# Decoder stack: three attentions, gated mix, quantized and plain feed-forward

A Trainium2 kernel in raw Bass, and a series of changes to it. Each change is traced through the code, then its result is given.

Two lanes each handle one batch element per pass, and `LOOPS` = 8 passes cover the batch of 16. SP, PE, ACT, DVE and Pool each walk the same merged list `STEPS` inside a hardware loop, so a step has one place in the program order of every engine. Matmul results go through three PSUM ring tensors, which PE claims, from the fourth use of a pass on, by waiting on the semaphores in `last_reads` of the use three before, and through one `acc` tensor per lane for "pv" and "mixv". SBUF buffers such as `PB`, `YO` and `parts` are reused under several views within a pass. Semaphores that count upward over the passes, together with each engine's program order, order the accesses, and SP also loads `X` and `C`, restacks heads through DRAM, and stores `out`.

## The inputs

The reference program's inputs, by name, type and shape:

~~~text
x: float32 [16, 256, 256]
ctx_1024: float32 [16, 256, 256]
L0_attn_w_qkv: float32 [256, 768]
L0_attn_w_proj: float32 [256, 256]
L0_attn_b_proj: float32 [256]
L0_xattn_Wi_w: float32 [8, 768]
L0_xattn_Wi_b: float32 [8]
L0_xattn_Wf_w: float32 [8, 768]
L0_xattn_Wf_b: float32 [8]
L0_xattn_gn_w: float32 [256]
L0_xattn_gn_b: float32 [256]
L0_ffn_w_gate: float32 [1024, 256]
L0_ffn_w_up: float32 [1024, 256]
L0_ffn_w_down: float32 [256, 1024]
L1_attn_w_qkv: float32 [256, 768]
L1_attn_w_proj: float32 [256, 256]
L1_attn_b_proj: float32 [256]
L1_xattn_wq_w: float32 [256, 256]
L1_xattn_wq_b: float32 [256]
L1_xattn_wk_w: float32 [256, 256]
L1_xattn_wk_b: float32 [256]
L1_xattn_wv_w: float32 [256, 256]
L1_xattn_wv_b: float32 [256]
L1_xattn_proj_w: float32 [256, 256]
L1_xattn_proj_b: float32 [256]
L1_ffn_W1: float32 [256, 1024]
L1_ffn_b1: float32 [1024]
L1_ffn_W2: float32 [1024, 256]
L1_ffn_b2: float32 [256]
~~~

## The kernel

This version passes the check below. Parts that the changes do not touch are left out, as marked.

~~~python
from contextlib import ExitStack
import numpy as np
import concourse.bass as bass
from concourse import mybir
F32 = mybir.dt.float32
F16 = mybir.dt.float16
BF16 = mybir.dt.bfloat16
ALU = mybir.AluOpType
ACT = mybir.ActivationFunctionType
AX = mybir.AxisListType
P = 128
LANES = 2
BATCH, TOK, DIM = 16, 256, 256
TT = TOK // P
KT = DIM // P
HEADS, HD = 16, 16
MH, MHD = 8, 32
INTER = 1024
IT = INTER // P
PAIRS = HEADS // 2
SLOT = 32
LOOPS = BATCH // LANES
RING = 3
PBUF = 4
MAGIC = 1.5 * 2.0 ** 23
EPS = 1e-5
NEG = -1e30
ATTN, XT, NORMS = 3, 5, 6
def lane_steps(lane):
    out = []
    def add(weight, name, occ=0, unit=0):
        out.append((weight, (name, lane, occ, unit)))
# ... lines 33 to 72 left out
OFFSET = 14
def merged():
    keyed = []
    for lane in range(LANES):
        at = lane * OFFSET
        for n, (w, step) in enumerate(lane_steps(lane)):
            keyed.append((at, lane, n, step))
            at += w
    return [k[-1] for k in sorted(keyed, key=lambda k: k[:3])]
RING_USES = {"ctx": 1, "xT": 1, "max": 1, "negmax": 1, "exp": 1, "heads": 1, "oT": 1, "proj": 1, "gates": 2,
             "decay": 1, "mix": 1, "mixnorm": 1, "quant": 1, "gateup": 2, "hT": 1, "down": 1, "up1": 1, "down1": 1}
def ring_uses(name, occ):
    return (3, 2, 2)[occ] if name == "qkv" else RING_USES.get(name, 0)
def plan():
    steps, used = [], 0
    for step in merged():
        steps.append((*step, used))
        used += ring_uses(step[0], step[2])
    return steps, used
STEPS, USED = plan()
NORM_OF = (0, 3, 4)
ACC_AT, ACC_MIX, ACC_USES = (0, 8, 12), 4, 16
G_STEPS, N_STEPS, Q_STEPS, H_STEPS = 6, 13, 9, 7
N_POOL = 3 + 7 * LANES
N_DVE = 3 + 4 + 2 * PAIRS + 2 * KT + 13
HI_STEPS = 4
# ... lines 99 to 114 left out
C_ID, C_COS, C_SIN, C_FUT, C_SEL = 0, P, P + TOK, P + 2 * TOK, 2 * P + 2 * TOK
C_ONE = C_SEL + MH * P
C_ALL = C_ONE + TOK
def decoder_kernel(nc, x, ctx, consts, w_qkv0, w_proj0, w_gates, b_gates, w_gate, w_up, w_down,
                   w_qkv1, w_proj1, wq, wk, wv, wo, cols, rows, w1, w2, out):
    es = ExitStack()
    with es:
        def sb(name, shape, dt=F32):
            return es.enter_context(nc.sbuf_tensor(name, shape, dt))
        def sem(name):
            return es.enter_context(nc.semaphore(name))
        def lanes(name, shape, dt=F32):
            return [sb(f"{name}{i}", shape, dt) for i in range(LANES)]
        def lane_sem(name):
            return [sem(f"{name}{i}") for i in range(LANES)]
        W_qkv = [sb("W_qkv0", [P, KT, 3 * DIM]), sb("W_qkv1", [P, KT, 3 * DIM])]
        W_swap = sb("W_swap", [P, KT, 2 * DIM])
# ... lines 132 to 154 left out
        X = lanes("X", [P, TT, DIM])
        XB = lanes("XB", [P, TT, DIM])
        YO = lanes("YO", [P, 2, TT, DIM])
        Y = [v[:, 0] for v in YO]
        O = [v[:, 1] for v in YO]
        QM = [v[:, :, :, :].rearrange("p a t d -> p (a t d)").bitcast(F16).rearrange("p (h t) -> p h t", h=MH) for v in YO]
        C = lanes("C", [P, TT, DIM])
        XT_ = lanes("XT", [P, KT, TOK])
        CT = lanes("CT", [P, KT, TOK])
        parts = lanes("parts", [P, 2, 2, KT, TOK], F16)
        QS = lanes("QS", [P, HEADS, TOK], F16)
        KS = lanes("KS", [P, PAIRS, TOK], F16)
        VA = lanes("VA", [P, TT, HEADS, SLOT])
        VM = lanes("VM", [P, TT, MH, 64])
        PB = lanes("PB", [P, PBUF, 4 * TOK])
        U = lanes("U", [P, 4, TOK])
        OT = XT_
# ... lines 172 to 181 left out
        GT = lanes("GT", [P, TOK])
# ... lines 183 to 190 left out
        part_dram = [nc.dram_tensor(f"part_dram{i}", [2, 2, KT, P, TOK], F16, kind="Internal").ap() for i in range(LANES)]
        ctx_dram = [nc.dram_tensor(f"ctx_dram{i}", [2, KT, P, TOK], F16, kind="Internal").ap() for i in range(LANES)]
        xm_dram = [nc.dram_tensor(f"xm_dram{i}", [2, KT, P, TOK], F16, kind="Internal").ap() for i in range(LANES)]
        ring = [es.enter_context(nc.psum_tensor(f"ring{i}", [P, 1024], F32)) for i in range(RING)]
        acc = [es.enter_context(nc.psum_tensor(f"acc{i}", [P, 512], F32)) for i in range(LANES)]
        loaded = sem("loaded")
        set_pool = sem("set_pool")
        set_dve = sem("set_dve")
        set_pe = sem("set_pe")
        ring_full = [sem(f"ring_full{i}") for i in range(RING)]
        x_loaded, c_loaded, stored = lane_sem("x_loaded"), lane_sem("c_loaded"), lane_sem("stored")
        xt_ready, ct_ready = lane_sem("xt_ready"), lane_sem("ct_ready")
        ctx_hi, ctx_lo, ctx_out, ctx_stacked = (lane_sem(n) for n in ("ctx_hi", "ctx_lo", "ctx_out", "ctx_stacked"))
        xm_hi, xm_lo, xm_out, xm_stacked = (lane_sem(n) for n in ("xm_hi", "xm_lo", "xm_out", "xm_stacked"))
        vm_ready, xb_ready = lane_sem("vm_ready"), lane_sem("xb_ready")
        rot_a, rot_b, rot = lane_sem("rot_a"), lane_sem("rot_b"), lane_sem("rot")
        hi_ready, lo_ready, part_out, stacked = (lane_sem(n) for n in ("hi_ready", "lo_ready", "part_out", "stacked"))
        v_ready, max_done, nm_hi, nm_lo = (lane_sem(n) for n in ("v_ready", "max_done", "nm_hi", "nm_lo"))
        nmT_ready, nm_row = lane_sem("nmT_ready"), lane_sem("nm_row")
        exp_done, pv_done, u_ready, rs_ready = (lane_sem(n) for n in ("exp_done", "pv_done", "u_ready", "rs_ready"))
        o_ready, ot_ready = lane_sem("o_ready"), lane_sem("ot_ready")
        y_ready, stats, moments = lane_sem("y_ready"), lane_sem("stats"), lane_sem("moments")
        eps_added, rstd_ready, x_ready = lane_sem("eps_added"), lane_sem("rstd_ready"), lane_sem("x_ready")
        g_dve, g_copy, g_abs, g_exp, g_log, m3_ready, gt_ready = (
            lane_sem(n) for n in ("g_dve", "g_copy", "g_abs", "g_exp", "g_log", "m3_ready", "gt_ready"))
        at_ready, eneg_ready, d_ready, c_ready = (lane_sem(n) for n in ("at_ready", "eneg_ready", "d_ready", "c_ready"))
        n_dve, n_sq, n_eps, n_rstd = (lane_sem(n) for n in ("n_dve", "n_sq", "n_eps", "n_rstd"))
        q_dve, xq_ready, xqt_ready = lane_sem("q_dve"), lane_sem("xq_ready"), lane_sem("xqt_ready")
# ... lines 219 to 221 left out
        def flat(lane, at, n):
            return PB[lane][:, :, :].rearrange("p b n -> p (b n)")[:, at:at + n]
        G = [flat(L, 0, 8 * TOK)[0:MH].rearrange("p (n t) -> p n t", n=8) for L in range(LANES)]
        KM = [flat(L, 3072, 1024).bitcast(F16).rearrange("p (h t) -> p h t", h=MH) for L in range(LANES)]
        XQ = [o.rearrange("p t d -> p (t d)")[:, 0:256].bitcast(BF16).rearrange("p (t d) -> p t d", t=TT) for o in O]
        XQT = [v[:, 0].bitcast(BF16).rearrange("p (k t) -> p k t", k=KT) for v in XT_]
        HQ = [flat(L, 0, 4096).rearrange("p (t n) -> p t n", t=TT)[:, :, 1024:1536].bitcast(BF16) for L in range(LANES)]
        HQT = [v[:, :, :].rearrange("p g t -> p (g t)").bitcast(BF16).rearrange("p (i t) -> p i t", i=IT) for v in U]
        def rot_t(lane, n):
            return flat(lane, 1024 * n, 1024)
        def decay(lane, h):
            return flat(lane, 384 * h, 384)
        def hid(lane, t):
            return flat(lane, 2048 * t, INTER)
        def hid_r(lane, t):
            return flat(lane, 2048 * t + 1024, INTER)
        def hid1(lane, i):
            return flat(lane, TOK * i, TOK)
        def turns(n):
            return len(range(n % RING, USED, RING))
        def reads_of(name, L, occ, unit):
            rot = [(rot_a[L], 1, 1)], [(rot_b[L], 1, 1)]
            low = [(lo_ready[L], ATTN * HI_STEPS, (occ + 1) * HI_STEPS)]
            v = [(v_ready[L], ATTN, occ + 1)]
            return {
                "ctx": [[(ct_ready[L], 1, 1), (ctx_hi[L], 1, 1)]],
                "xT": [[(xt_ready[L], XT, occ + 1)] + [(xm_hi[L], 1, 1)] * (occ == 1)],
                "qkv": [*rot, v] if occ == 0 else [low, v],
                "max": [[(max_done[L], ATTN * PAIRS, occ * PAIRS + unit + 1)]],
                "negmax": [[(nmT_ready[L], ATTN, occ + 1)]],
                "exp": [[(exp_done[L], ATTN * PAIRS, occ * PAIRS + unit + 1)]],
                "heads": [[(o_ready[L], ATTN, occ + 1)]],
                "oT": [[(ot_ready[L], ATTN, occ + 1)]],
                "proj": [[(y_ready[L], NORMS * TT, (NORM_OF[min(occ, 2)] + 1) * TT)]],
                "gates": [[(g_copy[L], 2, 2)], [(eneg_ready[L], 1, 1)]],
                "decay": [[(d_ready[L], 2 * MH, 4 * unit + 4)]],
                "mix": [[(c_ready[L], MH // 2, unit + 1)]],
                "mixnorm": [[(n_dve[L], N_STEPS, 5)]],
                "quant": [[(xqt_ready[L], 1, 1)]],
                "gateup": [[(relu_done[L], TT, unit + 1)], [(h_mul[L], TT, unit + 1)]],
                "hT": [[(hqt_ready[L], TT, unit + 1)]],
                "down": [[(y_ready[L], NORMS * TT, 3 * TT)]],
                "up1": [[(h1_ready[L], IT, 4 * unit + 4)]],
                "down1": [[(y_ready[L], NORMS * TT, 6 * TT)]],
            }.get(name, [])
        last_reads = []
        for name, L, occ, unit, _ in STEPS:
            last_reads += reads_of(name, L, occ, unit)
        assert len(last_reads) == USED
        block = es.enter_context(nc.Block())
        N_LOAD = 27
        late = flat(1, 2048, C_ALL - C_FUT)
        c_future, c_sel, c_ones = late[:, 0:P], late[:, P:P + MH * P], late[96:P, P + MH * P:]
        @block.sync
        def _(sp):
            def kt_major(w):
                return w.rearrange("(k p) n -> p k n", p=P)
            loads = [(cst[:, :], consts[:, 0:C_FUT]), (late, consts[:, C_FUT:C_ALL]), (W_qkv[0][:, :, :], kt_major(w_qkv0)),
                     (W_qkv[1][:, :, :], kt_major(w_qkv1)), (W_g[:, :, :], kt_major(w_gates)),
                     (b_g[:, :], b_gates.rearrange("(a n) -> a n", a=1)),
                     (W_o[:, 0], kt_major(w_proj0)), (W_o[:, 1], kt_major(w_proj1)), (W_o[:, 2], kt_major(wo)),
                     (W_x[:, 0], kt_major(wq)), (W_x[:, 1], kt_major(wk)), (W_x[:, 2], kt_major(wv)),
                     (W_1[:, :, :], kt_major(w1)), (W_2[:, :, :], kt_major(w2)),
                     (flat(0, 0, 2048).rearrange("p (k n) -> p k n", k=KT), kt_major(w_gate)),
                     (flat(0, 2048, 2048).rearrange("p (k n) -> p k n", k=KT), kt_major(w_up)),
                     (flat(1, 0, 2048).rearrange("p (k n) -> p k n", k=IT), kt_major(w_down)),
                     (col_b[:, 0:KT], cols[0:DIM].rearrange("(k p) -> p k", p=P)),
                     (col_b[:, KT:2 * KT], cols[DIM:2 * DIM].rearrange("(k p) -> p k", p=P)),
                     (col_b[:, 2 * KT:], cols[2 * DIM:].rearrange("(k p) -> p k", p=P))]
            loads += [(row_b[:, n, :], rows[n:n + 1, :].to_broadcast([P, DIM])) for n in range(7)]
            assert len(loads) == N_LOAD
            with nc.allow_non_contiguous_dma(reason="columns of biases, once"):
                for dst, src in loads:
                    sp.dma_start(dst, src).then_inc(loaded, 16)
            sp.wait_ge(loaded, 16 * N_LOAD)
            sp.wait_ge(set_pool, N_POOL)
            sp.wait_ge(set_dve, N_DVE)
            for L in range(LANES):
                sp.sem_inc(stored[L], 16)
            with sp.Fori(0, LOOPS) as it:
                for name, L, occ, unit, use in STEPS:
                    if name == "ctx":
                        sp.wait_ge(stored[L], it * 16 + 16)
                        row = (it * LANES + L) * TOK
                        sp.dma_start(X[L][:, :, :], x[bass.ds(row, TOK), :].rearrange("(t p) d -> p t d", p=P))\
                          .then_inc(x_loaded[L], 16)
                        sp.dma_start(C[L][:, :, :], ctx[bass.ds(row, TOK), :].rearrange("(t p) d -> p t d", p=P))\
                          .then_inc(c_loaded[L], 16)
                        sp.wait_ge(ctx_hi[L], it + 1)
                        sp.dma_start(ctx_dram[L][0].rearrange("k p t -> p k t"), parts[L][:, 0, 1]).then_inc(ctx_out[L], 16)
                        sp.wait_ge(ctx_lo[L], it + 1)
                        sp.dma_start(ctx_dram[L][1].rearrange("k p t -> p k t"), parts[L][:, 1, 1]).then_inc(ctx_out[L], 16)
                    if name == "xT" and occ == 1:
                        sp.wait_ge(xm_hi[L], it + 1)
                        sp.wait_ge(ctx_out[L], it * 32 + 32)
                        for slot, part in enumerate((0, 1, 0, 1)):
                            src = ctx_dram[L][part].rearrange("k p t -> (k p) t").rearrange("(h r) t -> r h t", r=MHD)
                            sp.dma_start(KM[L][SLOT * slot:SLOT * slot + SLOT, :, :], src).then_inc(ctx_stacked[L], 16)
                        sp.dma_start(xm_dram[L][0].rearrange("k p t -> p k t"), parts[L][:, 0, 0]).then_inc(xm_out[L], 16)
                        sp.wait_ge(xm_lo[L], it + 1)
                        sp.dma_start(xm_dram[L][1].rearrange("k p t -> p k t"), parts[L][:, 1, 0]).then_inc(xm_out[L], 16)
                        sp.wait_ge(xm_out[L], it * 32 + 32)
                        for slot, part in enumerate((0, 0, 1, 1)):
                            src = xm_dram[L][part].rearrange("k p t -> (k p) t").rearrange("(h r) t -> r h t", r=MHD)
                            sp.dma_start(QM[L][SLOT * slot:SLOT * slot + SLOT, :, :], src).then_inc(xm_stacked[L], 16)
                    if name == "qkv":
                        n = it * ATTN + occ
                        sp.wait_ge(hi_ready[L], n * HI_STEPS + HI_STEPS)
                        sp.dma_start(part_dram[L][0].rearrange("a k p t -> p a k t"), parts[L][:, 0]).then_inc(part_out[L], 16)
                        sp.wait_ge(lo_ready[L], n * HI_STEPS + HI_STEPS)
                        sp.dma_start(part_dram[L][1].rearrange("a k p t -> p a k t"), parts[L][:, 1]).then_inc(part_out[L], 16)
                        sp.wait_ge(part_out[L], n * 32 + 32)
                        for slot, part in enumerate((0, 1, 0)):
                            src = part_dram[L][part, 1].rearrange("k p t -> (k p) t").rearrange("(h r) t -> r h t", r=SLOT)
                            sp.dma_start(KS[L][SLOT * slot:SLOT * slot + SLOT, :, :], src).then_inc(stacked[L], 16)
                        for slot, part in enumerate((0, 0, 1)):
                            for odd in range(2):
                                src = part_dram[L][part, 0].rearrange("k p t -> (k p) t")\
                                    .rearrange("(h two r) t -> two r h t", two=2, r=HD)[odd]
                                at = SLOT * slot + HD * odd
                                sp.dma_start(QS[L][at:at + HD, odd::2, :], src).then_inc(stacked[L], 16)
                    if name == "negmax":
                        n = it * ATTN + occ
                        sp.wait_ge(nmT_ready[L], n + 1)
                        for part in range(2):
                            sp.dma_start(QS[L][96 + part:97 + part, :, :], nmT[L][HEADS * part:HEADS * part + HEADS, :])\
                              .then_inc(nm_row[L], 16)
                    if name == "down1":
                        row = (it * LANES + L) * TOK
                        sp.wait_ge(x_ready[L], (it * NORMS + NORMS) * TT)
                        sp.dma_start(out[bass.ds(row, TOK), :].rearrange("(t p) d -> p t d", p=P), X[L][:, :, :])\
                          .then_inc(stored[L], 16)
            for L in range(LANES):
                sp.wait_ge(stored[L], 16 * LOOPS + 16)
        @block.tensor
        def _(pe):
            def claim(it, n):
                if n >= RING:
                    for done, per_pass, count in last_reads[n - RING]:
                        pe.wait_ge(done, it * per_pass + count)
                return ring[n % RING]
            def filled(ins, n):
                ins.then_inc(ring_full[n % RING], 1)
            def turn_x(src, bank):
                for k in range(KT):
                    for t in range(TT):
                        ins = pe.transpose(bank[:, k * TOK + t * P:k * TOK + t * P + P], src[:, t, k * P:(k + 1) * P], ident)
                return ins
            def rows_out(bank, at, w, c0, xt):
                for m in range(KT):
                    for k in range(KT):
                        ins = pe.matmul(bank[:, at + m * TOK:at + (m + 1) * TOK], w[:, k, c0 + m * P:c0 + (m + 1) * P],
                                        xt[:, k, :], start=(k == 0), stop=(k == KT - 1))
                return ins
            def tokens_out(bank, xt, w, n=KT):
                for t in range(TT):
                    for k in range(n):
                        ins = pe.matmul(bank[:, t * DIM:(t + 1) * DIM], xt(k)[:, t * P:(t + 1) * P], w[:, k],
                                        start=(k == 0), stop=(k == n - 1))
                return ins
            pe.wait_ge(set_pool, 1)
            pe.wait_ge(set_dve, 3)
            pe.matmul(ring[0][:, 0:3], ones_sq[:, :], w_scale[:, :, 0], start=True, stop=True).then_inc(set_pe, 1)
            pe.wait_ge(set_pool, N_POOL)
            pe.wait_ge(set_dve, N_DVE)
            with pe.Fori(0, LOOPS) as it:
                for name, L, occ, unit, n in STEPS:
                    if name == "ctx":
                        b = claim(it, n)
                        pe.wait_ge(c_loaded[L], it * 16 + 16)
                        filled(turn_x(C[L], b), n)
                    elif name == "xT":
                        b = claim(it, n)
                        if occ == 0:
# ... lines 396 to 399 left out
                    elif name == "qkv":
                        b = claim(it, n)
                        pe.wait_ge(xt_ready[L], it * XT + (1, 3, 4)[occ])
                        w = W_qkv[min(occ, 1)]
                        if occ == 2:
                            pe.wait_ge(ct_ready[L], it + 1)
                            rows_out(b, 0, W_x[:, 0], 0, XT_[L])
                            filled(rows_out(b, 512, W_x[:, 1], 0, CT[L]), n)
# ... lines 408 to 434 left out
                        for t in range(TT):
                            ins = pe.transpose(b[0:32, t * P:(t + 1) * P],
                                               nm2[L][:, t].rearrange("p a h -> p (a h)"), ident16[:, :])
                        filled(ins, n)
                    elif name == "exp":
                        b = claim(it, n)
                        if unit == 0:
                            pe.wait_ge(nm_row[L], (it * ATTN + occ) * 32 + 32)
                        for j in range(2):
                            for t in range(TT):
                                ins = pe.matmul(b[:, j * 512 + t * TOK:j * 512 + (t + 1) * TOK],
                                                KS[L][:, unit, t * P:(t + 1) * P], QS[L][:, 2 * unit + j, :],
                                                start=True, stop=True)
                        filled(ins, n)
                    elif name == "pv":
                        pe.wait_ge(exp_done[L], (it * ATTN + occ) * PAIRS + 2 * unit + 2)
                        if unit == 0:
                            pe.wait_ge(v_ready[L], it * ATTN + occ + 1)
                        if unit:
                            pe.wait_ge(u_ready[L], it * ACC_USES + ACC_AT[occ] + unit)
                        for t in range(TT):
                            for j in range(4):
                                src = PB[L][:, (2 * unit + j // 2) % PBUF, :]
                                at = (j % 2) * 512 + t * TOK
                                ins = pe.matmul(acc[L][SLOT * j:SLOT * j + SLOT, 0:TOK],
                                                VA[L][:, t, 4 * unit + j, :], src[:, at:at + TOK],
                                                start=(t == 0), stop=(t == TT - 1))
                        ins.then_inc(pv_done[L], 1)
                    elif name == "heads" or name == "mixnorm":
                        b = claim(it, n)
                        pe.wait_ge(u_ready[L], it * ACC_USES + (ACC_AT[occ] if name == "heads" else ACC_MIX) + 4)
                        for t in range(TT):
                            for g in range(4):
                                ins = pe.transpose(b[:, t * 512 + g * P:t * 512 + (g + 1) * P],
                                                   U[L][:, g, t * P:(t + 1) * P], ident)
                        filled(ins, n)
                    elif name == "oT":
                        b = claim(it, n)
                        pe.wait_ge(o_ready[L], it * ATTN + occ + 1)
                        filled(turn_x(O[L], b), n)
                    elif name == "proj":
                        b = claim(it, n)
                        pe.wait_ge(ot_ready[L], it * ATTN + occ + 1)
                        filled(tokens_out(b, lambda k: OT[L][:, k, :], W_o[:, occ]), n)
                    elif name == "gates":
                        b = claim(it, n)
                        pe.wait_ge(xt_ready[L], it * XT + 2)
                        pe.wait_ge(ct_ready[L], it + 1)
                        pe.matmul(b[0:40, 0:TOK], b_g[:, :], ones[0:1, :], start=True, stop=False)
                        for k in range(6):
# ... lines 485 to 514 left out
                    elif name == "mixv":
                        pe.wait_ge(c_ready[L], it * 4 + unit + 1)
                        pe.wait_ge(vm_ready[L], it + 1)
                        pe.wait_ge(u_ready[L], it * ACC_USES + ACC_MIX + unit)
                        for j in range(2):
                            pe.matmul(acc[L][64 * j:64 * j + 64, 0:TOK], VM[L][:, 0, 2 * unit + j, :],
# ... lines 521 to 552 left out
                    elif name == "up1":
                        b = claim(it, n)
                        pe.wait_ge(xt_ready[L], it * XT + 5)
                        for m in range(4):
                            for k in range(KT):
# ... lines 558 to 569 left out
        def _(act):
            def full(it, n):
                act.wait_ge(ring_full[n % RING], it * turns(n) + n // RING + 1)
                return ring[n % RING]
            act.wait_ge(set_pool, N_POOL)
            act.wait_ge(set_dve, N_DVE)
            with act.Fori(0, LOOPS) as it:
                for name, L, occ, unit, n in STEPS:
                    if name == "ctx":
                        b = full(it, n)
                        act.activation(parts[L][:, 0, 1].rearrange("p k t -> p (k t)"), b[:, 0:512], ACT.Copy)\
                           .then_inc(ctx_hi[L], 1)
                        act.activation(CT[L][:, :, :].rearrange("p k t -> p (k t)"), b[:, 0:512], ACT.Copy)\
                           .then_inc(ct_ready[L], 1)
                        act.activation(VM[L][:, :, :, 0:MHD].rearrange("p t h d -> p (t h) d"),
                                       C[L][:, :, :].rearrange("p t (h d) -> p (t h) d", d=MHD), ACT.Copy)\
                           .then_inc(vm_ready[L], 1)
                    elif name == "xT":
                        b = full(it, n)
                        if occ == 1:
                            act.activation(parts[L][:, 0, 0].rearrange("p k t -> p (k t)"), b[:, 0:512], ACT.Copy)\
                               .then_inc(xm_hi[L], 1)
                        ins = act.activation(XT_[L][:, :, :].rearrange("p k t -> p (k t)"), b[:, 0:512], ACT.Copy)
                        ins.then_inc(xt_ready[L], 1)
                    elif name == "qkv":
                        hi = parts[L][:, 0].rearrange("p a k t -> p (a k t)")
# ... lines 596 to 616 left out
                    elif name == "exp":
                        b = full(it, n)
                        if unit >= PBUF:
                            act.wait_ge(pv_done[L], it * ACC_USES + ACC_AT[occ] + (unit - PBUF) // 2 + 1)
                        act.activation(PB[L][:, unit % PBUF, :], b[:, :], ACT.Exp, scale=HD ** -0.5)\
                           .then_inc(exp_done[L], 1)
                    elif name in ("pv", "mixv"):
                        k = (ACC_AT[occ] if name == "pv" else ACC_MIX) + unit
                        act.wait_ge(pv_done[L], it * ACC_USES + k + 1)
                        act.activation(U[L][:, unit, :], acc[L][:, 0:TOK], ACT.Copy)\
                           .then_inc(u_ready[L], 1)
                    elif name == "oT":
                        b = full(it, n)
                        act.activation(OT[L][:, :, :].rearrange("p k t -> p (k t)"), b[:, 0:512], ACT.Copy)\
                           .then_inc(ot_ready[L], 1)
                    elif name == "gates":
                        b = full(it, n)
                        act.activation(G[L][:, 0, :], b[32:40, 0:TOK], ACT.Copy).then_inc(g_copy[L], 1)
                        act.activation(G[L][:, 5, :], b[0:8, 0:TOK], ACT.Copy).then_inc(g_copy[L], 1)
                        act.wait_ge(g_copy[L], it * 2 + 1)
                        act.activation(G[L][:, 1, :], G[L][:, 0, :], ACT.Abs).then_inc(g_abs[L], 1)
                        act.wait_ge(g_abs[L], it + 1)
                        act.activation(G[L][:, 2, :], G[L][:, 1, :], ACT.Exp, scale=-1.0).then_inc(g_exp[L], 1)
                        act.wait_ge(g_exp[L], it + 1)
# ... lines 641 to 643 left out
                        act.activation(eneg[L][:, :, :], b[:, 0:TOK].rearrange("p (t c) -> p t c", t=TT)[:, :, 32:40],
                                       ACT.Exp, scale=-1.0).then_inc(eneg_ready[L], 1)
                    elif name == "decay":
                        b = full(it, n)
                        act.wait_ge(at_ready[L], it + 1)
                        for j in range(2):
                            h = 2 * unit + j
                            D = decay(L, h)
# ... lines 652 to 676 left out
        def _(dve):
            def full(it, n):
                dve.wait_ge(ring_full[n % RING], it * turns(n) + n // RING + 1)
                return ring[n % RING]
            def setup(ins):
                ins.then_inc(set_dve, 1)
# ... lines 683 to 716 left out
            assert n + 13 == N_DVE
            dve.wait_ge(set_pool, N_POOL)
            dve.wait_ge(set_dve, N_DVE)
            def layer_norm(it, L, norm):
# ... lines 721 to 724 left out
                for t in range(TT):
                    dve.wait_ge(set_pool, N_POOL)
                    dve.wait_ge(stats[L], k * TT + t + 1)
                    dve.bn_aggr(mv[L][:, t], st[L][:, t]).then_inc(moments[L], 1)
# ... lines 729 to 734 left out
            def flat2(a):
                return a.rearrange("p a b -> p (a b)")
            with dve.Fori(0, LOOPS) as it:
                for name, L, occ, unit, n in STEPS:
                    if name == "ctx":
                        dve.wait_ge(ctx_hi[L], it + 1)
                        dve.wait_ge(ct_ready[L], it + 1)
                        dve.tensor_tensor(flat2(parts[L][:, 1, 1]), flat2(CT[L][:, :, :]), flat2(parts[L][:, 0, 1]), ALU.subtract)\
                           .then_inc(ctx_lo[L], 1)
                    elif name == "xT" and occ == 1:
                        dve.wait_ge(xm_hi[L], it + 1)
                        dve.wait_ge(xt_ready[L], it * XT + 2)
                        dve.tensor_tensor(flat2(parts[L][:, 1, 0]), flat2(XT_[L][:, :, :]), flat2(parts[L][:, 0, 0]), ALU.subtract)\
                           .then_inc(xm_lo[L], 1)
                    elif name == "qkv":
                        hi = parts[L][:, 0].rearrange("p a k t -> p (a k t)")
# ... lines 751 to 806 left out
                    elif name == "gates":
                        Gl = G[L]
                        g = it * G_STEPS
                        def step(ins):
                            ins.then_inc(g_dve[L], 1)
                        dve.wait_ge(g_copy[L], it * 2 + 2)
                        dve.wait_ge(g_log[L], it + 1)
                        step(dve.scalar_tensor_tensor(out=Gl[:, 4, :], in0=Gl[:, 0, :], scalar=0.0, in1=Gl[:, 3, :],
                                                      op0=ALU.min, op1=ALU.subtract))
                        dve.wait_ge(g_dve[L], g + 1)
                        step(dve.tensor_tensor_scan(Gl[:, 6, :], ones[:, :], Gl[:, 4, :], 0.0, ALU.mult, ALU.add))
                        dve.wait_ge(g_dve[L], g + 2)
                        dve.tensor_tensor(GT[L][0:MH, :], Gl[:, 5, :], Gl[:, 6, :], ALU.subtract).then_inc(gt_ready[L], 1)
                        dve.wait_ge(gt_ready[L], it * 2 + 1)
                        step(dve.tensor_tensor_scan(Gl[:, 7, :], GT[L][0:MH, :], GT[L][0:MH, :], NEG, ALU.max, ALU.max))
                        dve.wait_ge(g_dve[L], g + 3)
                        dve.tensor_tensor(GT[L][32:32 + MH, :], Gl[:, 6, :], Gl[:, 7, :], ALU.add).then_inc(gt_ready[L], 1)
                        dve.tensor_copy(M3[L][0:MH, :], Gl[:, 7, :]).then_inc(m3_ready[L], 1)
                        dve.wait_ge(m3_ready[L], it * 3 + 1)
                        step(dve.tensor_tensor(Gl[:, 0, :], Gl[:, 7, :], M3[L][0:MH, :], ALU.subtract))
                        dve.wait_ge(g_dve[L], g + 4)
                        step(dve.tensor_copy(Mm[L][:, :], Gl[:, 0, :]))
                        dve.wait_ge(g_dve[L], g + 5)
                        dve.tensor_copy(M3[L][32:32 + MH, :], Mm[L][:, :]).then_inc(m3_ready[L], 1)
                        step(dve.tensor_tensor(Gl[:, 1, :], Gl[:, 0, :], Mm[L][:, :], ALU.subtract))
                        dve.wait_ge(g_dve[L], g + 6)
                        dve.tensor_copy(M3[L][64:64 + MH, :], Gl[:, 1, :]).then_inc(m3_ready[L], 1)
                        b = full(it, n + 1)
                        dve.tensor_copy(aT[L][:, :, :], b[:, 0:TOK].rearrange("p (t c) -> p t c", t=TT)[:, :, 0:MH])\
                           .then_inc(at_ready[L], 1)
                    elif name == "mix":
                        b = full(it, n)
                        dve.wait_ge(d_ready[L], it * 2 * MH + 4 * unit + 4)
                        D = flat(L, 768 * unit, 768).rearrange("p (j n) -> p j n", j=2)
# ... lines 841 to 844 left out
                    elif name == "mixnorm":
# ... lines 846 to 848 left out
                        def wide(a):
                            return a[:, :].rearrange("p (h d) -> p h d", d=1).to_broadcast([P, heads, MHD])
                        def by_head(a):
                            return a.rearrange("p t (h d) -> p (t h) d", d=MHD)
                        def step(ins):
                            ins.then_inc(n_dve[L], 1)
                        dve.wait_ge(eneg_ready[L], it + 1)
                        step(dve.scalar_tensor_tensor(out=den[L][:, :], in0=b[:, :, MHD], scalar=-1.0,
                                                      in1=eneg[L][:, :, :].rearrange("p t h -> p (t h)"),
# ... lines 858 to 889 left out
                        def step(ins):
                            ins.then_inc(q_dve[L], 1)
# ... lines 892 to 918 left out
                        def step(ins):
                            ins.then_inc(h_dve[L], 1)
# ... lines 921 to 948 left out
        def _(pool):
            def setup(ins):
                ins.then_inc(set_pool, 1)
            setup(pool.memset(ones_sq[:, :], 1.0))
            setup(pool.memset(half[:, :], -0.5))
            setup(pool.memset(ones[:, :], 1.0))
            for L in range(LANES):
                setup(pool.memset(QS[L][:, :, :], 0.0))
                setup(pool.memset(M3[L][:, :], 0.0))
                setup(pool.memset(GT[L][:, :], 0.0))
                setup(pool.memset(VA[L][:, :, :, :], 0.0))
                setup(pool.memset(VM[L][:, :, :, :], 0.0))
            pool.wait_ge(set_pool, 3 + 5 * LANES)
            for L in range(LANES):
                setup(pool.memset(VA[L][:, :, :, HD:HD + 1], 1.0))
                setup(pool.memset(VM[L][:, :, :, MHD:MHD + 1], 1.0))
            assert 3 + 7 * LANES == N_POOL
            pool.wait_ge(set_pool, N_POOL)
            pool.wait_ge(set_dve, N_DVE)
            def residual(it, L, at, norms, bias):
                if norms:
                    pool.wait_ge(x_ready[L], (it * NORMS + norms) * TT)
                else:
                    pool.wait_ge(x_loaded[L], it * 16 + 16)
                pool.tensor_tensor(XB[L][:, :, :], X[L][:, :, :], row_b[:, bias:bias + 1, :].to_broadcast([P, TT, DIM]),
                                   ALU.add).then_inc(xb_ready[L], 1)
            def inverse_root(it, L, norm):
                k = it * NORMS + norm
                pool.wait_ge(eps_added[L], k + 1)
                pool.tensor_tensor(rstd[L][:, :], ve[L][:, :], half[:, 0:TT], ALU.pow).then_inc(rstd_ready[L], 1)
            with pool.Fori(0, LOOPS) as it:
                for name, L, occ, unit, n in STEPS:
                    if name == "qkv":
                        if occ == 0:
                            pool.wait_ge(rot_a[L], it + 1)
                            pool.wait_ge(rot_b[L], it + 1)
                            pool.tensor_tensor(rot_t(L, 2), rot_t(L, 0), rot_t(L, 1), ALU.add).then_inc(rot[L], 1)
                        residual(it, L, occ, NORM_OF[occ], (0, 2, 3)[occ])
                    elif name == "gates":
                        residual(it, L, 0, 1, 1)
                    elif name == "up1" and unit == 0:
                        residual(it, L, 0, 5, 4)
                    elif name in ("proj", "down", "down1"):
                        inverse_root(it, L, {"proj": NORM_OF[occ], "down": 2, "down1": 5}[name])
                    elif name == "mixnorm":
                        pool.wait_ge(n_dve[L], it * N_STEPS + 11)
                        pool.tensor_tensor(vr[L][:, :], vr[L][:, :], half[:, 0:TT * MH], ALU.pow).then_inc(n_rstd[L], 1)
                        inverse_root(it, L, 1)
def kernel(**inputs):
# ... lines 998 to 1002 left out
    def cont(v):
        return _np.ascontiguousarray(v)
# ... lines 1005 to 1022 left out
    args = {n: nc.dram_tensor(f"in_{n}", v.shape, _mybir.dt.from_np(v.dtype), kind="ExternalInput").ap()
            for n, v in arrays.items()}
    args["out"] = nc.dram_tensor("out_0", (BATCH * TOK, DIM), _mybir.dt.float32, kind="ExternalOutput").ap()
# ... lines 1026 to 1029 left out
~~~

## The check

Each version is built for the chip and then run in the instruction-level simulator with its race detector on. The run must end, and the outputs must be finite and agree with the reference within bounds. A version can fail by a data race (a PSUM bank conflict among them), a semaphore race, a deadlock, NaN or inf, wrong values, a read of memory that it has not written, or a refusal by the build. The simulator fills memory that was never written with NaN and refuses most reads of bytes that still belong to an earlier tile.

## Change 1, to the kernel above

This one passes the check and is taken as given; a later change starts from it.

~~~diff
--- before.py
+++ after.py
@@ -296,12 +296,10 @@
             sp.wait_ge(loaded, 16 * N_LOAD)
             sp.wait_ge(set_pool, N_POOL)
             sp.wait_ge(set_dve, N_DVE)
-            for L in range(LANES):
-                sp.sem_inc(stored[L], 16)
             with sp.Fori(0, LOOPS) as it:
                 for name, L, occ, unit, use in STEPS:
                     if name == "ctx":
-                        sp.wait_ge(stored[L], it * 16 + 16)
+                        sp.wait_ge(stored[L], it * 16)
                         row = (it * LANES + L) * TOK
                         sp.dma_start(X[L][:, :, :], x[bass.ds(row, TOK), :].rearrange("(t p) d -> p t d", p=P))\
                           .then_inc(x_loaded[L], 16)
@@ -352,7 +350,7 @@
                         sp.dma_start(out[bass.ds(row, TOK), :].rearrange("(t p) d -> p t d", p=P), X[L][:, :, :])\
                           .then_inc(stored[L], 16)
             for L in range(LANES):
-                sp.wait_ge(stored[L], 16 * LOOPS + 16)
+                sp.wait_ge(stored[L], 16 * LOOPS)
         @block.tensor
         def _(pe):
             def claim(it, n):
~~~

## Change 2, to the kernel above

~~~diff
--- before.py
+++ after.py
@@ -450,8 +450,7 @@
                         pe.wait_ge(exp_done[L], (it * ATTN + occ) * PAIRS + 2 * unit + 2)
                         if unit == 0:
                             pe.wait_ge(v_ready[L], it * ATTN + occ + 1)
-                        if unit:
-                            pe.wait_ge(u_ready[L], it * ACC_USES + ACC_AT[occ] + unit)
+                        pe.wait_ge(u_ready[L], it * ACC_USES + ACC_AT[occ] + unit)
                         for t in range(TT):
                             for j in range(4):
                                 src = PB[L][:, (2 * unit + j // 2) % PBUF, :]
~~~

The change makes the PE wait on `u_ready` in every "pv" step, `unit` 0 included, where it had waited only for later units. Two things are to be checked: whether ACT can reach `it * ACC_USES + ACC_AT[occ]` on `u_ready[L]` without needing the matmuls behind that wait, and whether that count matches the copies of `acc[L]` into `U[L]` made before that step.

ACT raises `u_ready[L]` once for each copy from `acc[L]` to `U[L]`, in the "pv" and "mixv" steps. The copy at place `k` of a pass waits for `pv_done[L]` at `it * ACC_USES + k + 1`, which the matmuls of its own step raise. The new wait needs copies up to place `ACC_AT[occ]` - 1, hence `pv_done[L]` at `it * 16 + ACC_AT[occ]`. The matmuls behind the wait raise it to one more than that. PE's own "mixnorm" or "heads" step before it has already waited for the same count, since each asks for four past its start, so no circle closes.

A "pv" group takes heads `4 * unit + j`, so 16 heads make 4 groups. "mixv" takes `2 * unit + j`, so `MH` = 8 heads make 4 more. Three attentions and the mix give 16, which is `ACC_USES`. `ACC_AT` = (0, 8, 12) and `ACC_MIX` = 4 place them at 0-3, 8-11, 12-15 and 4-7. At `unit` 0 the copies already due in the pass are 0, 8 or 12, exactly the count awaited. In pass 0 the first value is 0 and is met at once.

Verdict: it passes the check.

Result: the version passed the check.

## Change 3, to the kernel above

~~~diff
--- before.py
+++ after.py
@@ -237,6 +237,8 @@
             return flat(lane, 2048 * t + 1024, INTER)
         def hid1(lane, i):
             return flat(lane, TOK * i, TOK)
+        def plain(eng):
+            eng.wait_ge(set_pool, N_POOL)
         def turns(n):
             return len(range(n % RING, USED, RING))
         def reads_of(name, L, occ, unit):
@@ -244,8 +246,8 @@
             low = [(lo_ready[L], ATTN * HI_STEPS, (occ + 1) * HI_STEPS)]
             v = [(v_ready[L], ATTN, occ + 1)]
             return {
-                "ctx": [[(ct_ready[L], 1, 1), (ctx_hi[L], 1, 1)]],
-                "xT": [[(xt_ready[L], XT, occ + 1)] + [(xm_hi[L], 1, 1)] * (occ == 1)],
+                "ctx": [[(ct_ready[L], 1, 1), (ctx_lo[L], 1, 1)]],
+                "xT": [[(xt_ready[L], XT, occ + 1)] + [(xm_lo[L], 1, 1)] * (occ == 1)],
                 "qkv": [*rot, v] if occ == 0 else [low, v],
                 "max": [[(max_done[L], ATTN * PAIRS, occ * PAIRS + unit + 1)]],
                 "negmax": [[(nmT_ready[L], ATTN, occ + 1)]],
@@ -253,7 +255,7 @@
                 "heads": [[(o_ready[L], ATTN, occ + 1)]],
                 "oT": [[(ot_ready[L], ATTN, occ + 1)]],
                 "proj": [[(y_ready[L], NORMS * TT, (NORM_OF[min(occ, 2)] + 1) * TT)]],
-                "gates": [[(g_copy[L], 2, 2)], [(eneg_ready[L], 1, 1)]],
+                "gates": [[(g_dve[L], G_STEPS, 2), (g_abs[L], 1, 1)], [(eneg_ready[L], 1, 1)]],
                 "decay": [[(d_ready[L], 2 * MH, 4 * unit + 4)]],
                 "mix": [[(c_ready[L], MH // 2, unit + 1)]],
                 "mixnorm": [[(n_dve[L], N_STEPS, 5)]],
~~~

The change releases the ring banks of "ctx", "xT" and the first "gates" use on `ctx_lo`, `xm_lo`, `g_dve` and `g_abs`, and adds an uncalled helper `plain`. Two things are to be checked: whether `g_dve` at 2 and `g_abs` at 1 per pass imply both `g_copy` reads are complete, and whether DVE and ACT reach every new count without needing a PE step behind the `claim`.

ACT reads the first "gates" bank in two copies, `b[32:40, 0:TOK]` and `b[0:8, 0:TOK]`, each raising `g_copy[L]` by 1. DVE's first `step` there follows `dve.wait_ge(g_copy[L], it * 2 + 2)`, and its second waits for `g_dve[L]` at `g + 1`. Count 2 of the six per pass thus stands after both reads; `g_abs` adds only that the Abs ran. Likewise `ctx_lo` is raised by a subtract that waited for `ctx_hi` and `ct_ready`, and `xm_lo` by one that waited for `xm_hi` and `xt_ready`. Each new condition contains the old one.

A `claim` of use `n` waits for the readers of use `n - RING`, three back. "gates" takes two uses, so the claim that needs its first bank lies in a later step. DVE's `ctx_lo` and `xm_lo` need only ACT's copies from the filled bank. `g_dve` at 2 needs `g_copy` and `g_log`, whose chain starts with Abs and Exp on `G[L]`. The steps that raise these counts stand before the claim's step in `STEPS`, and none needs a fill behind the claim. Every use still has one entry, so the assert on `USED` holds, and `plain` is never called.

Verdict: it passes the check.

Result: the version passed the check.

## Change 4, on top of change 1

This one passes the check and is taken as given; some later changes start from it.

~~~diff
--- before.py
+++ after.py
@@ -448,8 +448,7 @@
                         pe.wait_ge(exp_done[L], (it * ATTN + occ) * PAIRS + 2 * unit + 2)
                         if unit == 0:
                             pe.wait_ge(v_ready[L], it * ATTN + occ + 1)
-                        if unit:
-                            pe.wait_ge(u_ready[L], it * ACC_USES + ACC_AT[occ] + unit)
+                        pe.wait_ge(u_ready[L], it * ACC_USES + ACC_AT[occ] + unit)
                         for t in range(TT):
                             for j in range(4):
                                 src = PB[L][:, (2 * unit + j // 2) % PBUF, :]
~~~

## Change 5, on top of change 4

~~~diff
--- before.py
+++ after.py
@@ -296,6 +296,8 @@
             sp.wait_ge(loaded, 16 * N_LOAD)
             sp.wait_ge(set_pool, N_POOL)
             sp.wait_ge(set_dve, N_DVE)
+            for L in range(LANES):
+                sp.sem_inc(stored[L], 16)
             with sp.Fori(0, LOOPS) as it:
                 for name, L, occ, unit, use in STEPS:
                     if name == "ctx":
~~~

The change adds an increment of 16 on each `stored` semaphore before the SP loop and leaves the loop wait and final wait as they are. Two things are to be checked: whether `stored[L] >= it * 16` implies the previous pass's store from `X[L]` has landed before the next load, and whether `stored[L] >= 16 * LOOPS` implies the last store to `out` has landed.

`sp.sem_inc(stored[L], 16)` now puts 16 on each semaphore before any store, while the version it starts from counts stores alone. The wait `it * 16` of pass `it` is met by the priming and `it` - 1 stores, so it no longer implies that the previous pass's store has landed. That store reads `X[L]` and the next load writes it, both from SP's queue and both with the 128 partitions outermost, so both split over the engines alike. The Trainium skill's page on DMA states that within one queue of one engine an earlier descriptor has finished reading when a later one completes. What order is left on `X[L]` comes from that queue rule, and the rule does not cover the writes to `out`.

The final wait is `16 * LOOPS`, 128. Priming gives 16 and seven stores give 112, which together make 128. The eighth store's 16 come on top, and no printed wait on any engine asks for them. SP can leave its program while the last rows of `out` are being written, a semaphore race at the end on both lanes.

Verdict: it fails with a semaphore race.

Result: the version failed with a semaphore race.

~~~text
SemaphoreRace: The program ends on core 0 but no engine of the core is ordered after these semaphore increments. Wait for each on core 0 before the program ends (a plain Pool drain also waits for Pool's own DMAs):
  semaphore $111 stored0: SP (I-296) (incremented it to 144)
  semaphore $112 stored1: SP (I-298) (incremented it to 144)
~~~

## Change 6, on top of change 4

~~~diff
--- before.py
+++ after.py
@@ -253,7 +253,7 @@
                 "heads": [[(o_ready[L], ATTN, occ + 1)]],
                 "oT": [[(ot_ready[L], ATTN, occ + 1)]],
                 "proj": [[(y_ready[L], NORMS * TT, (NORM_OF[min(occ, 2)] + 1) * TT)]],
-                "gates": [[(g_copy[L], 2, 2)], [(eneg_ready[L], 1, 1)]],
+                "gates": [[(g_dve[L], G_STEPS, 2), (g_abs[L], 1, 1)], [(eneg_ready[L], 1, 1)]],
                 "decay": [[(d_ready[L], 2 * MH, 4 * unit + 4)]],
                 "mix": [[(c_ready[L], MH // 2, unit + 1)]],
                 "mixnorm": [[(n_dve[L], N_STEPS, 5)]],
@@ -310,11 +310,11 @@
                         sp.wait_ge(ctx_lo[L], it + 1)
                         sp.dma_start(ctx_dram[L][1].rearrange("k p t -> p k t"), parts[L][:, 1, 1]).then_inc(ctx_out[L], 16)
                     if name == "xT" and occ == 1:
-                        sp.wait_ge(xm_hi[L], it + 1)
                         sp.wait_ge(ctx_out[L], it * 32 + 32)
                         for slot, part in enumerate((0, 1, 0, 1)):
                             src = ctx_dram[L][part].rearrange("k p t -> (k p) t").rearrange("(h r) t -> r h t", r=MHD)
                             sp.dma_start(KM[L][SLOT * slot:SLOT * slot + SLOT, :, :], src).then_inc(ctx_stacked[L], 16)
+                        sp.wait_ge(xm_hi[L], it + 1)
                         sp.dma_start(xm_dram[L][0].rearrange("k p t -> p k t"), parts[L][:, 0, 0]).then_inc(xm_out[L], 16)
                         sp.wait_ge(xm_lo[L], it + 1)
                         sp.dma_start(xm_dram[L][1].rearrange("k p t -> p k t"), parts[L][:, 1, 0]).then_inc(xm_out[L], 16)
~~~

The change releases the first "gates" bank on `g_dve` and `g_abs` instead of `g_copy`, and moves SP's `xm_hi` wait below the DMAs into `KM`. Two things are to be checked: whether `g_dve` at 2 per pass implies both ACT copies have read the bank, and whether the waits left ahead of the `KM[L]` DMAs order them after the earlier uses of those `PB[L]` bytes.

ACT's two copies from the first "gates" bank raise `g_copy[L]` to 2 per pass, and DVE's first `step` waits for `it * 2 + 2`. Its second waits for the first, so `g_dve` at 2 stands after both reads. The bank's release holds.

`KM[L]` is `flat(L, 3072, 1024)`, which is slot 3 of `PB[L]`. In the first attention ACT writes exp `unit` 3 there, and PE reads it in "pv" `unit` 1 for `j` 2 and 3, where `(2 * unit + j // 2) % PBUF` is 3. The `xm_hi` wait stood after all this, since ACT raises it behind its "pv" copies, each of which waited for `pv_done[L]`. Now only `ctx_out` at `it * 32 + 32` is left, and that counts stores from the "ctx" step. SP's last earlier wait for the lane is `nmT_ready` in "negmax", and exp `unit` 0 needs the `nm_row` DMAs issued after it. Unless a wait for the other lane happens to stand between, SP can send the context into slot 3 of `PB[L]` while "pv" `unit` 1 has yet to read it. In "pv" PE waits on `exp_done`, not on `ctx_stacked`, so read and write race.

Verdict: it fails with a data race.

Result: the version failed with a data race.

~~~text
RaceCondition: Single-core race (core 0)
READ(PB1) without proper synchronization with prior op WRITE(PB1) that updates ctx_stacked1 to 16, but this READ only waited on ctx_stacked1 >= 0. The prior op is SDMA packets on HWDGE queue of SP (qSPDynamicHW) engines 0,1,2,3,4,5,6,7,8,9,10,11,12,13,14,15 (#71 on engine 0).
Prior Instruction I-186 :  SP DMACopy wait:S[ctx_out1]>=R[SP_tmp_169] out=[dt.float16@PB1_set+6144:[[8192, 32], [256, 8], [1, 256]]] in=[dt.float16@ctx_dram1_set:[[256, 32], [8192, 8], [1, 256]]] queue=qSPDynamicHW mode=Copy oob_is_err=True cce_op=AluOpType.bypass single_packet=False ant_dge_precooked=True  update:S[ctx_stacked1]+=16
[cut]
~~~

## Change 7, on top of change 2

~~~diff
--- before.py
+++ after.py
@@ -352,7 +352,7 @@
                         sp.dma_start(out[bass.ds(row, TOK), :].rearrange("(t p) d -> p t d", p=P), X[L][:, :, :])\
                           .then_inc(stored[L], 16)
             for L in range(LANES):
-                sp.wait_ge(stored[L], 16 * LOOPS + 16)
+                sp.wait_ge(stored[L], 16 * LOOPS)
         @block.tensor
         def _(pe):
             def claim(it, n):
~~~

The change lowers SP's final wait on `stored` from `16 * LOOPS + 16` to `16 * LOOPS`, and keeps the priming increment and the loop wait. Two things are to be checked: whether the loop wait `it * 16 + 16` holds each load of `X[L]` until the previous store has landed, and whether the final count is reached only once the last store to `out` has landed.

`sp.sem_inc(stored[L], 16)` runs before the loop, and each pass adds 16 by its one store in "down1". At the "ctx" step of pass `it` the semaphore can reach 16 from the priming and `it * 16` from the stores issued so far. The wait asks for `it * 16 + 16`, the whole of it. Every load of `X[L]` therefore stands behind the full completion of the previous store, and this place holds.

`LOOPS` is 8, so the changed final wait asks for 128. The wait in pass `it` = 7 had already asked for `7 * 16 + 16`, also 128, made of the priming and seven stores. The final wait is thus met before the eighth store is even issued, and it orders nothing. That store adds its 16 above 128, and no printed wait on any engine names a higher count of `stored[L]`. After `sp.dma_start(out[bass.ds(row, TOK), :]...` of the last pass, SP runs off its end with the transfer in flight. The program ends unordered with those increments in both lanes, a semaphore race, and the last rows of `out` need not have landed.

Verdict: it fails with a semaphore race.

Result: the version failed with a semaphore race.

~~~text
SemaphoreRace: The program ends on core 0 but no engine of the core is ordered after these semaphore increments. Wait for each on core 0 before the program ends (a plain Pool drain also waits for Pool's own DMAs):
  semaphore $111 stored0: SP (I-298) (incremented it to 144)
  semaphore $112 stored1: SP (I-300) (incremented it to 144)
~~~
